# A change to a kernel

A Trainium2 kernel in raw Bass. Each change is traced through the code before it is run; then its result is given, and at the end why.

## The inputs

From the reference program:

~~~python
kernel_name = 'mk_gnn_resnorm_d4_gnn_r8_800c17'
~~~

The reference program's inputs, by name, type and shape:

~~~text
x: float32 [6250, 64]
src: int32 [206250]
dst: int32 [206250]
edge_attr_64: float32 [206250, 64]
edge_type_8: int32 [206250]
L0_gnn_w1: float32 [64, 64]
L0_gnn_b1: float32 [64]
L0_gnn_w2: float32 [64, 64]
L0_gnn_b2: float32 [64]
L1_gnn_fc_weight: float32 [8, 64, 64]
L1_gnn_attn_weight: float32 [8, 128, 1]
L2_gnn_eps: float32 [1]
L2_gnn_W1: float32 [64, 128]
L2_gnn_b1: float32 [128]
L2_gnn_W2: float32 [128, 64]
L2_gnn_b2: float32 [64]
L3_gnn_W_node: float32 [64, 64]
L3_gnn_W_edge: float32 [64, 64]
L3_gnn_attn_query: float32 [4, 16]
L3_gnn_attn_key: float32 [4, 16]
L3_gnn_attn_edge: float32 [4, 16]
L3_gnn_bias: float32 [64]
~~~

## The kernel

This version passes the check below. Parts that the changes do not touch are left out, as marked.

~~~python
from contextlib import ExitStack
import itertools
import concourse.bass as bass
from concourse import mybir
F32 = mybir.dt.float32
BF16 = mybir.dt.bfloat16
I32 = mybir.dt.int32
ALU = mybir.AluOpType
ACT = mybir.ActivationFunctionType
AX = mybir.AxisListType.X
PE_ONLY = (mybir.EngineType.PE,)
P = 128
N = 6250
NB = -(-N // P)
NLAST = N - (NB - 1) * P
E = 206250
T = -(-E // P)
EP = T * P
G = -(-(T + NB - 1) // P)
V = G * P
VU = T + NB - 1
VP = V * P
# ... lines 23 to 28 left out
QUAD = 4
# ... lines 30 to 38 left out
D = 64
R = 8
H = 4
HD = D // H
AW = 68
BANK = 512
BPB = BANK // AW
PAIRS = -(-BPB // 2)
NG = NB // BPB
W1ROW = D + 1
W3ROW = H * (HD + 1) + H
# ... lines 50 to 53 left out
class Count:
    def __init__(self, sem):
        self.sem, self.n = sem, 0
    def on(self, ins, k=1):
        ins.then_inc(self.sem, k)
        self.n += k
        return self.n
class Before:
    def __init__(self, sync, pool, vector):
        self.sync, self.pool, self.vector = sync, pool, vector
class Beside:
# ... lines 65 to 70 stand in the diff
    def ps(name, shape, dt=F32):
        return ctx.enter_context(nc.psum_tensor(name, shape, dt))
    return sb, ps
def linked(engine, count):
    def link(ins):
        engine.wait_ge(count.sem, count.on(ins))
    return link
# ... lines 78 to 81 left out
def build(nc, x, src, dst, edge_attr, etype, w0a, b0a, w0b, b0b, fc, attn, eps2, w2a, b2a, w2b, b2b,
          wn, we, aq, ak, ae, bias3, out):
    with ExitStack() as whole:
        sb, _ = fresh(nc, whole)
        live = []
        def sem(name):
            live.append(nc.alloc_semaphore(name=name))
            return live[-1]
        def recycle():
            nc.all_engine_barrier()
            nc.clear_and_free_semaphores(live)
            nc.all_engine_barrier()
            live.clear()
        def dram(name, shape, dt=F32):
            return nc.dram_tensor(name, shape, dt, kind="Internal").ap()
        ident = sb("ident", [P, P])
        ones = sb("ones", [P, P])
        below = sb("below", [P, P])
        iota = sb("iota", [P, P])
# ... lines 101 to 115 left out
        runstart = sb("runstart", [P, NB], I32)
        in_scale = sb("in_scale", [P, NB])
        eps_s = sb("eps_s", [P, 1])
        xcur = sb("xcur", [P, NB, D])
        agg = sb("agg", [P, NB, AW])
        table0 = dram("table0", (NB * P, D))
        table1 = dram("table1", (NB * P * R, W1ROW))
        table2 = dram("table2", (NB * P, D))
        table3 = dram("table3", (NB * P, W3ROW))
# ... lines 125 to 128 left out
        spread1 = dram("spread1", (VP + 1, R))
        spread3 = dram("spread3", (VP + 1, H))
        nodes1 = dram("nodes1", (NB * P, R))
        nodes3 = dram("nodes3", (NB * P, H))
# ... lines 133 to 140 left out
        with ExitStack() as st:
            tsb, tps = fresh(nc, st)
# ... lines 143 to 153 left out
            after = tsb("after", [P, G, P])
# ... lines 155 to 170 left out
            deg = tsb("deg", [P, NB])
            root = tsb("root", [P, NB])
# ... lines 173 to 189 left out
            loaded = sem("loaded")
# ... lines 191 to 199 left out
            deg_ready = sem("deg_ready")
            root_ready = sem("root_ready")
            xs_ready = sem("xs_ready")
            xs_out = sem("xs_out")
            chain = Count(sem("setup_chain"))
# ... lines 205 to 228 left out
            with nc.Block() as block:
# ... lines 230 to 377 left out
                def _(act):
# ... lines 379 to 398 left out
                def _(pe):
# ... lines 400 to 453 left out
        def zero_sums(acc, summed):
            for b in range(NG):
                last = nc.tensor.matmul(acc[:, b * BANK:(b + 1) * BANK], zeros16[:, 0:P], zeros16[:], start=True, stop=True,
                                        skip_group_check=True)
# ... lines 458 to 470 stand in the diff
            zeroed = sem("zeroed")
            def sync(sp):
                sp.wait_ge(blank, 1)
                for table, cols in ((spread1, R), (spread3, H)):
                    rows = table[0:VP, :].rearrange("(p j) r -> p (j r)", p=P)
                    for n in range(cols):
                        sp.dma_start(rows[:, n * V:(n + 1) * V], zero[:]).then_inc(zeroed, 16)
                sp.wait_ge(zeroed, 16 * (R + H))
            def vector(dve):
                nc.vector.memset(zero[:], 0.0).then_inc(blank, 1)
            return sync, vector
        def edge_scores(tsb, tps):
# ... lines 483 to 497 left out
            chain = Count(sem("ve_chain"))
# ... lines 499 to 534 left out
            def keep(before):
                nc.vector.tensor_copy(part[:, before * C:(before + 1) * C], turn[:, W:W + C]).then_inc(unit_kept, 1)
            def vector(dve, i):
                for u in range(UNITS):
                    dve.wait_ge(turned, (i - 1) * UNITS + u + 1)
                    nc.vector.tensor_copy(feat_t[:], turn[:, 0:W]).then_inc(unit_kept, 1)
                    if u == 1:
                        dve.wait_ge(part_out, i * 16)
                    keep((u - 1) % UNITS)
# ... lines 544 to 571 left out
        def one_hots(act, neg, dist, hot, at, dist_ready, before, hot_ready):
# ... lines 573 to 575 left out
            for k in range(QUAD):
# ... lines 577 to 583 stand in the diff
                empty_sync, empty_vector = empty(tsb) if empty else (None, None)
# ... lines 585 to 589 left out
                acc = tps(f"acc_{tag}", [P, NG * BANK])
                chunk_ready = sem(f"chunk_ready_{tag}")
                gathered = [sem(f"gathered_{tag}_{s}") for s in range(SLOTS)]
                gathered_last = {k: sem(f"gathered_last_{tag}_{k}") for k in range(0, CH - (V - VU), QUAD)}
                dist_ready = sem(f"dist_ready_{tag}")
                hot_ready = sem(f"hot_ready_{tag}")
# ... lines 596 to 601 stand in the diff
                        def columns(i, s, first):
                            c = i * SLOTS + s
                            if not first:
                                act.wait_ge(summed, 1 + i * (BODY // QUAD) + (s + 1 - SLOTS) * CH // QUAD)
                            nc.scalar.copy(idx_c[:, s], src_tl[:, bass.ds(c * CH, CH)]).then_inc(chunk_ready, 1)
                            nc.scalar.copy(neg_c[:, s], neg_tl[:, bass.ds(c * CH, CH)]).then_inc(chunk_ready, 1)
                        def hots(i, s, first, end=CH):
                            act.wait_ge(chunk_ready, 2 * (i * SLOTS + s + 1))
                            for k in range(0, end, QUAD):
                                n = s * CH + k
                                if not (first and n < DEPTH):
                                    act.wait_ge(summed, 1 + i * (BODY // QUAD) + (n - DEPTH) // QUAD + 1)
# ... lines 614 to 624 left out
                        with act.Fori(2, ITERS) as i:
# ... lines 626 to 631 stand in the diff
                            for s in range(SLOTS):
                                want = held(pool, 2 * (i * SLOTS + s + 1))
                                pool.wait_ge(one, 1)
                                pool.wait_ge(chunk_ready, want)
                                last = s == SLOTS - 1 and end < CH
                                for k in range(end if last else CH):
                                    pool.indirect_dma_start(rows[:, s, k, 0:D], None, table, bass.IndirectOffsetOnAxis(idx_c[:, s, k:k + 1], 0))\
                                        .then_inc(gathered_last[k // QUAD * QUAD] if last else gathered[s], 16)
                        steps(pool, body)
                    @block.vector
                    def _(dve):
# ... lines 643 to 654 stand in the diff
                        pe.wait_ge(one, 1)
                        def body(i, first, end):
                            for s in range(SLOTS):
                                last = s == SLOTS - 1 and end < CH
                                _, at = nc.values_load_multi_w_load_instructions(
# ... lines 660 to 662 left out
                                for k in range(end if last else CH):
                                    n = s * CH + k
                                    if last and k % QUAD == 0:
                                        pe.wait_ge(gathered_last[k], 16 * QUAD)
                                    if more and not first:
                                        more.tensor(pe, i, n)
                                    if k % QUAD == 0:
                                        pe.wait_ge(hot_ready, i * (BODY // QUAD) + n // QUAD + 1)
                                    ins = add_visit(acc, at[k], hot[:, n % DEPTH], rows[:, s, k, :])
                                    if k % QUAD == QUAD - 1:
                                        ins.then_inc(summed, 1)
# ... lines 674 to 683 stand in the diff
            PIECE = 16
            LAST = (0, P // 2), (P // 2, 3 * P // 4), (3 * P // 4, VU - (G - 1) * P)
            with ExitStack() as st:
                tsb, tps = fresh(nc, st)
# ... lines 688 to 705 left out
                acc = tps(f"acc_{tag}", [P, NG * BANK])
                work = tps(f"work_{tag}", [P, BANK])
                if edge_scores is not None:
                    tile_c = tsb(f"tile_c_{tag}", [P, 2, 1], I32)
                    edge_c = tsb(f"edge_c_{tag}", [P, 2, P * heads])
                    edge_in = [sem(f"edge_in_{tag}_{s}") for s in range(2)]
# ... lines 712 to 718 left out
                gathered = [sem(f"gathered_{tag}_{s}") for s in range(2)]
                gathered_last = {q0: sem(f"gathered_last_{tag}_{q0}") for q0, _ in LAST[1:]}
# ... lines 721 to 736 left out
                summed = sem(f"summed_{tag}")
                one = sem(f"one_{tag}")
                warm = tsb(f"warm_{tag}", [P, 1])
# ... lines 740 to 761 left out
                with nc.Block() as block:
                    @block.scalar
                    def _(act):
# ... lines 765 to 802 left out
                    def _(pool):
# ... lines 804 to 821 left out
                    def _(sp):
                        if own_row is not None:
                            sp.dma_start(own_s, own_row.partition_broadcast(P)).then_inc(own_in, 16)
                        first_part.sync(sp)
                        for n in range(len(PARTS)):
                            sp.wait_ge(x_ready, n + 1)
                            done = result_out(sp, PARTS[n][0] * BPB, PARTS[n][1] * BPB, x_out)
                        sp.wait_ge(x_out, done)
# ... lines 830 to 845 left out
                            def link(ins):
                                done[0] += 1
                                ins.then_inc(chain_sem, 1)
                                dve.wait_ge(chain_sem, turn * LINKS + done[0])
# ... lines 850 to 950 left out
                    def _(pe):
# ... lines 952 to 956 left out
                        def body(g, u, uses, first, turn=None, q0=0, q1=P):
# ... lines 958 to 991 left out
                            for lo in range(q0, q1, CH):
                                at = places[lo] if lo in places else offsets(g, lo)
                                pe.wait_ge(msg_ready, g * (P // PIECE) + lo // PIECE + 1)
                                for k in range(lo, min(lo + CH, q1)):
                                    if k % QUAD == 0:
                                        pe.wait_ge(hot_ready, g * (P // QUAD) + k // QUAD + 1)
                                    ins = add_visit(acc, at[k - lo], hot[:, k % RING], msg[:, (k // PIECE) % 2, k % PIECE, :])
                                    if k % QUAD == QUAD - 1:
                                        ins.then_inc(summed, 1)
                        groups(pe, body)
        def normalise(tag, y, tmp, small, result_out=None):
            chain = Count(sem(f"norm_chain_{tag}"))
# ... lines 1004 to 1008 left out
            with nc.Block() as block:
                @block.vector
                def _(dve):
                    link = linked(dve, chain)
                    link(nc.vector.reduce_sum(mean, y[:], AX))
                    link(nc.vector.tensor_scalar(mean, mean, 1.0 / D, None, ALU.mult))
                    link(nc.vector.tensor_tensor(y[:], y[:], along(mean, D), ALU.subtract))
                    link(nc.vector.tensor_tensor(tmp[:], y[:], y[:], ALU.mult))
                    link(nc.vector.reduce_sum(var, tmp[:], AX))
                    nc.vector.tensor_scalar(var, var, 1.0 / D, EPS, ALU.mult, ALU.add).then_inc(var_ready, 1)
                    dve.wait_ge(std_ready, 1)
                    link(nc.vector.reciprocal(rstd, std))
                    nc.vector.tensor_tensor(xcur[:], y[:], along(rstd, D), ALU.mult).then_inc(x_ready, 1)
                @block.scalar
                def _(act):
                    act.wait_ge(var_ready, 1)
                    nc.scalar.sqrt(std, var).then_inc(std_ready, 1)
                @block.sync
                def _(sp):
                    if result_out is not None:
# ... lines 1029 to 1042 stand in the diff
                y = tsb(f"y_{tag}", [P, BPB, D])
                square = tsb(f"square_{tag}", [P, BPB, D])
# ... lines 1045 to 1048 left out
                stage, node = emit["buffers"](tsb)
                t_ps = tps(f"t_ps_{tag}", [P, BANK])
# ... lines 1051 to 1061 stand in the diff
                g_done = sem(f"g_done_{tag}")
                gt_ready = sem(f"gt_ready_{tag}")
# ... lines 1064 to 1070 left out
                z_kept = sem(f"z_kept_{tag}")
                staged = sem(f"staged_{tag}")
# ... lines 1073 to 1079 stand in the diff
                NODE_DONE = {b: ORDER.index((b, 0)) + 1 for b in range(BPB)}
                SIDES = slice(0, D), slice(D, P)
# ... lines 1082 to 1085 left out
                def groups(engine, body):
# ... lines 1087 to 1089 left out
                    for g in range(NG - AHEAD, NG):
                        body(g, False)
# ... lines 1092 to 1104 stand in the diff
                                emit["store"](sp, stage, g * BPB + b, b).then_inc(staged, 16)
                        groups(sp, body)
                        sp.dma_start(node_rows(nodes), node[:]).then_inc(nodes_out, 16)
                        sp.wait_ge(staged, 16 * NB)
# ... lines 1109 to 1114 stand in the diff
                            pool.indirect_dma_start(edges, bass.IndirectOffsetOnAxis(runstart[0:k, b:b + 1], 0), node[0:k, b, :], None)\
                                .then_inc(scattered, 16)
                        pool.wait_ge(scattered, 16 * NB)
                    @block.vector
                    def _(dve):
# ... lines 1120 to 1123 left out
                        def layer_norm(g):
                            done = [0]
                            def link(ins):
                                done[0] += 1
                                ins.then_inc(chain_sem, 1)
                                dve.wait_ge(chain_sem, g * LINKS + done[0])
# ... lines 1130 to 1140 left out
                            nc.vector.tensor_scalar(var, var, 1.0 / D, EPS, ALU.mult, ALU.add).then_inc(var_ready, 1)
# ... lines 1142 to 1148 left out
                        def body(g, first):
                            dve.wait_ge(tx_done, g + 1)
                            nc.vector.tensor_copy(x_t[:], t_ps[:, 0:PAIRS * P]).then_inc(xt_ready, 1)
                            if exists(g + 3):
                                inputs(h[:, 0:BPB], g + 3).then_inc(h_ready, 1)
                            if exists(g + 1):
                                layer_norm(g + 1)
                        if BPB % 2:
                            start = linked(dve, w_chain)
# ... lines 1158 to 1167 stand in the diff
                        layer_norm(0)
                        groups(dve, body)
                    @block.scalar
                    def _(act):
                        def keep(g, ms, first):
                            for m in ms:
# ... lines 1174 to 1177 left out
                                emit["keep"](z_ps[:, m % 3], half, stage, node, g * BPB + b, b).then_inc(z_kept, 1)
                        EARLY = range(0, PRODUCTS // 2)
                        LATE = range(PRODUCTS // 2, PRODUCTS)
                        def hidden_rows(g):
                            act.wait_ge(g_done, 2 * g + 2)
                            for n in range(2):
                                rs = slice(0, P) if hidden == P else SIDES[n]
                                nc.scalar.activation(g_t[rs, n, 0:WIDTHS[n]], g_ps[rs, n, 0:WIDTHS[n]], func, bias=ba[rs, 0:1]).then_inc(gt_ready, 1)
                        def root(g):
                            act.wait_ge(var_ready, g + 1)
                            nc.scalar.sqrt(std, var).then_inc(std_ready, 1)
                        def body(g, first):
                            if exists(g + 2):
                                hidden_rows(g + 2)
                            keep(g, EARLY, first)
# ... lines 1193 to 1209 stand in the diff
                            for j in range(PAIRS):
                                last = nc.tensor.transpose(t_ps[:, j * P:(j + 1) * P], h[:, 2 * j:2 * j + 2].rearrange("p b f -> p (b f)"), ident[:])
# ... lines 1212 to 1218 stand in the diff
                                    pe.wait_ge(z_kept, g * PRODUCTS + m - 2)
# ... lines 1220 to 1222 left out
                                lo, hi = split[half]
                                rs = SIDES[b % 2]
                                nc.tensor.matmul(z_ps[:, m % 3, 0:hi - lo], x_t[rs, b // 2 * P:(b // 2 + 1) * P], wsum[rs, lo:hi], start=True, stop=True)\
# ... lines 1226 to 1232 stand in the diff
                                nc.tensor.matmul(g_ps[to, n, 0:WIDTHS[n]], wa[SIDES[n], :], h_t[SIDES[n], 0:WIDTHS[n]], start=True, stop=True)\
# ... lines 1234 to 1240 stand in the diff
                                j = b // 2
                                ins = nc.tensor.matmul(o_ps[:, b % 2, j * D:(j + 1) * D], g_t[rs, b % 2, j * P:(j + 1) * P], wb[rs, :], start=True, stop=True)
                                if b >= BPB - 2:
# ... lines 1244 to 1250 stand in the diff
                            for j in range(PAIRS):
# ... lines 1252 to 1267 left out
        def target_rows(tag, cols, heads, nodes, edges, target, parts, by_relation):
            def make(tsb, tps, spare):
# ... lines 1270 to 1280 left out
                chain = Count(sem(f"spread_chain_{tag}"))
# ... lines 1282 to 1285 left out
                def sync(sp):
                    for k in range(parts):
                        at = slice(k * W, (k + 1) * W)
                        if k >= 1:
                            sp.wait_ge(part_ready, k)
                        sp.dma_start(starts[:], places[:, at, :]).then_inc(starts_in, 16)
                        if by_relation:
                            sp.dma_start(et_s[:], types[:, at]).then_inc(starts_in, 16)
                        if k >= 1:
                            sp.dma_start(out_places[:, :, (k - 1) * W:k * W], part).then_inc(part_out, 16)
                    sp.wait_ge(part_ready, parts)
                    sp.dma_start(out_places[:, :, (parts - 1) * W:V], part).then_inc(part_out, 16)
                    sp.wait_ge(part_out, 16 * parts)
                    for h in range(heads):
                        sp.dma_start(target[:, h].rearrange("q (g c) -> q g c", c=P), target_d[h].rearrange("(g q c) -> q g c", q=P, c=P)).then_inc(target_in, 16)
                def pool(pool):
                    pool.indirect_dma_start(first[:], None, nodes, bass.IndirectOffsetOnAxis(first_dst[:, 0:1], 0)).then_inc(first_in, 16)
                def vector(dve):
                    link = linked(dve, chain)
                    dve.wait_ge(first_in, 16)
                    for k in range(parts):
# ... lines 1307 to 1315 left out
                        if by_relation:
                            link(nc.vector.scalar_tensor_tensor(part[:, 0], et_s[:], 0.0, starts[:, :, 0], ALU.is_equal, ALU.mult))
                            for r in range(1, R):
                                link(nc.vector.scalar_tensor_tensor(pick, et_s[:], float(r), starts[:, :, r], ALU.is_equal, ALU.mult))
                                last = nc.vector.tensor_tensor(part[:, 0], part[:, 0], pick, ALU.add)
                                if r < R - 1:
                                    link(last)
                        last.then_inc(part_ready, 1)
# ... lines 1324 to 1379 stand in the diff
                link(nc.vector.reduce_sum(score_w[:, 0, :], prod[:], AX))
                link(nc.vector.tensor_tensor(prod[:], fc_s[:], at[:, :, D:2 * D], ALU.mult))
                link(nc.vector.reduce_sum(score_w[:, 1, :], prod[:], AX))
                for half in range(2):
                    to = wsum[:, half * (HALF + R):half * (HALF + R) + HALF].rearrange("p (r f) -> p r f", f=W1ROW)
                    rs = slice(half * R // 2, (half + 1) * R // 2)
                    link(nc.vector.tensor_copy(to[:, :, 0:D], fc_s[:, rs, :]))
                    link(nc.vector.tensor_copy(to[:, :, D], score_w[:, 0, rs]))
                return nc.vector.tensor_copy(wsum[:, HALF:HALF + R], score_w[:, 1, :])
            def keep1(z, half, stage, node, block, b):
                if half == 0:
                    nc.scalar.copy(node[:, bass.ds(block, 1), :], z[:, HALF:HALF + R].unsqueeze(1))
                return nc.scalar.copy(stage[:, b, half * HALF:(half + 1) * HALF], z[:, 0:HALF])
# ... lines 1393 to 1413 stand in the diff
            target = lsb("target1", [P, 1, V])
# ... lines 1415 to 1434 stand in the diff
            node3 = lsb("node3", [P, NB, H])
            KEY = H * (HD + 1)
            def w3_load(sp, loaded):
                for n in range(2):
# ... lines 1439 to 1446 stand in the diff
                    link(nc.vector.tensor_tensor(prod3[:], wn_s[:], att_s[:, n], ALU.mult))
                    last = nc.vector.reduce_sum(wsum[:, KEY + n * H:KEY + (n + 1) * H], prod3[:].rearrange("p (h d) -> p h d", h=H), AX)
                    if n == 0:
                        link(last)
                return last
            def keep3(z, half, stage, node, block, b):
                heads = z[:, 0:KEY].rearrange("p (h d) -> p h d", h=H)
                nc.scalar.copy(stage[:, b, 0:KEY].rearrange("p (h d) -> p h d", h=H)[:, :, 0:HD], heads[:, :, 0:HD])
                nc.scalar.copy(node[:, bass.ds(block, 1), :], z[:, KEY + H:KEY + 2 * H].unsqueeze(1))
                return nc.scalar.copy(stage[:, b, KEY:KEY + H], z[:, KEY:KEY + H])
# ... lines 1457 to 1476 stand in the diff
                if b1 == NB:
# ... lines 1478 to 1495 left out
        args.append(nc.dram_tensor(name, a.shape, mybir.dt.from_np(a.dtype), kind="ExternalInput").ap())
# ... lines 1497 to 1499 left out
~~~

## The check

Each version is built for the chip and then run in the instruction-level simulator with its race detector on. The run must end, and the outputs must be finite and agree with the reference within bounds. A version can fail by a data race, a semaphore race, a deadlock, NaN or inf, wrong values, a read of memory that it has not written, or a refusal by the build. The simulator fills memory that was never written with NaN and refuses most reads of bytes that still belong to an earlier tile.

## Change 1, to the kernel above

~~~diff
--- before.py
+++ after.py
@@ -65,6 +65,10 @@
     def __init__(self, sync, vector_first, vector, vector_last, tensor, tensor_last):
         self.sync, self.vector_first, self.vector, self.vector_last = sync, vector_first, vector, vector_last
         self.tensor, self.tensor_last = tensor, tensor_last
+class Weights:
+    def __init__(self, sync, vector, wa, ba, wb, bb, wsum):
+        self.sync, self.vector = sync, vector
+        self.wa, self.ba, self.wb, self.bb, self.wsum = wa, ba, wb, bb, wsum
 def fresh(nc, ctx):
     def sb(name, shape, dt=F32):
         return ctx.enter_context(nc.sbuf_tensor(name, shape, dt))
@@ -458,13 +462,11 @@
             last.then_inc(summed, 1)
         def add_visit(acc, at, hot, row):
             return nc.tensor.matmul(acc[:, bass.ds(at, row.shape[-1])], hot, row, start=False, stop=True, skip_group_check=True)
-        def keep_sums(dve, acc, summed, kept, width, visits=VU):
-            dve.wait_ge(summed, 1 + visits // QUAD)
-            for b in range(NG):
-                nc.vector.tensor_copy(agg[:, b * BPB:(b + 1) * BPB, 0:width],
-                                      acc[:, b * BANK:b * BANK + BPB * AW].rearrange("p (b f) -> p b f", f=AW)[:, :, 0:width])\
-                    .then_inc(kept, 1)
-            dve.wait_ge(kept, NG)
+        SUMS_BY_ACT = 3
+        def keep_sums(copy, acc, kept, banks):
+            for b in banks:
+                copy(agg[:, b * BPB:(b + 1) * BPB, 0:D + 1],
+                     acc[:, b * BANK:b * BANK + BPB * AW].rearrange("p (b f) -> p b f", f=AW)[:, :, 0:D + 1]).then_inc(kept, 1)
         def empty_spreads(tsb):
             zero = tsb("zero", [P, V])
             blank = sem("zero_blank")
@@ -577,7 +579,7 @@
                 nc.scalar.activation(dist[:, u, k], iota[:], ACT.Abs, bias=neg[:, k:k + 1]).then_inc(dist_ready, 1)
             act.wait_ge(dist_ready, before * QUAD + QUAD)
             nc.scalar.activation(hot[:, at:at + QUAD], dist[:, u], ACT.Relu, bias=ones[:, 0:1], scale=-1.0).then_inc(hot_ready, 1)
-        def gather_sum(tag, table, beside=None, empty=None):
+        def gather_sum(tag, table, weights, func, beside=None, empty=None, degrees=None):
             with ExitStack() as st:
                 tsb, tps = fresh(nc, st)
                 more = beside(tsb, tps) if beside else None
@@ -596,6 +598,19 @@
                 summed = sem(f"summed_{tag}")
                 kept = sem(f"kept_{tag}")
                 one = sem(f"one_{tag}")
+                warm = tsb(f"warm_{tag}", [P, 1])
+                if degrees:
+                    deg = tsb("in_deg", [P, NB])
+                    root = tsb("in_root", [P, NB])
+                    total = tsb("total", [P, NB])
+                    count_ps = tps("count_ps", [P, 2, P])
+                    deg_ready = sem("in_deg_ready")
+                    root_ready = sem("in_root_ready")
+                    counts_ready = sem("counts_ready")
+                    counts_done = sem("counts_done")
+                    degree_of = acc[:].rearrange("p (n x) -> p n x", x=BANK)[:, :, 0:BPB * AW].rearrange("p n (b f) -> p n b f", f=AW)[:, :, :, D]
+                    def by_bank(a):
+                        return a.rearrange("p (n b) -> p n b", b=BPB)
                 with nc.Block() as block:
                     @block.scalar
                     def _(act):
@@ -626,6 +641,13 @@
                             body(i, False, False)
                         for s in range(1, SLOTS):
                             hots(ITERS - 1, s, False, CH if s < SLOTS - 1 else CH - (V - VU))
+                        if degrees:
+                            nc.scalar.sqrt(warm[:], ones[:, 0:1])
+                            act.wait_ge(deg_ready, 1)
+                            nc.scalar.sqrt(root[:], deg[:]).then_inc(root_ready, 1)
+                        act.wait_ge(summed, 1 + VU // QUAD)
+                        keep_sums(nc.scalar.copy, acc, kept, range(NG - SUMS_BY_ACT, NG))
+                        nc.scalar.activation(warm[:], ones[:, 0:1], func)
                     @block.gpsimd
                     def _(pool):
                         def body(i, first, end):
@@ -643,12 +665,23 @@
                         nc.vector.memset(rows[:, :, :, D:D + 1], 1.0).then_inc(one, 1)
                         if empty:
                             empty_vector(dve)
+                        weights.vector(dve)
                         if more:
                             more.vector_first(dve)
                             with dve.Fori(1, ITERS) as i:
                                 more.vector(dve, i)
                             more.vector_last(dve)
-                        keep_sums(dve, acc, summed, kept, D + 1)
+                        dve.wait_ge(summed, 1 + VU // QUAD)
+                        if degrees:
+                            nc.vector.tensor_scalar(by_bank(deg[:]), degree_of, 1.0, None, ALU.max).then_inc(deg_ready, 1)
+                            nc.vector.tensor_copy(by_bank(total[:]), degree_of).then_inc(counts_ready, 1)
+                        keep_sums(nc.vector.tensor_copy, acc, kept, range(NG - SUMS_BY_ACT))
+                        if degrees:
+                            dve.wait_ge(root_ready, 1)
+                            nc.vector.reciprocal(in_scale[:], root[:]).then_inc(kept, 1)
+                            dve.wait_ge(counts_done, 1)
+                            nc.vector.tensor_copy(degrees[:], count_ps[:, :, 0:NB]).then_inc(kept, 1)
+                        dve.wait_ge(kept, NG + (2 if degrees else 0))
                     @block.tensor
                     def _(pe):
                         zero_sums(acc, summed)
@@ -674,10 +707,17 @@
                         steps(pe, body)
                         if more:
                             more.tensor_last(pe)
-                    if empty:
-                        block.sync(empty_sync)
-                    if more:
-                        block.sync(more.sync)
+                        if degrees:
+                            pe.wait_ge(counts_ready, 1)
+                            nc.tensor.matmul(count_ps[:, 0, 0:NB], below[:], total[:], start=True, stop=True)
+                            nc.tensor.matmul(count_ps[:, 1, 0:NB], ones[:], total[:], start=True, stop=True).then_inc(counts_done, 1)
+                    @block.sync
+                    def _(sp):
+                        weights.sync(sp)
+                        if empty:
+                            empty_sync(sp)
+                        if more:
+                            more.sync(sp)
         def attend(tag, table, idx_tl, row, width, score_at, heads, target, curve, before_first, result_out, own_row=None, edge_scores=None):
             sums = width if heads == 1 else heads * (HD + 1)
             part = sums // heads
@@ -1029,14 +1069,32 @@
                         sp.wait_ge(x_ready, 1)
                         n = result_out(sp, x_out)
                         sp.wait_ge(x_out, n)
-        def node_layer(tag, w_in, b_in, w_out, b_out, hidden, func, inputs, cols, split, nodes, edges, emit, make_weights):
+        def weights_of(tag, lsb, w_in, b_in, w_out, b_out, hidden, cols, load, compute):
+            wa = lsb(f"wa_{tag}", [P, hidden])
+            ba = lsb(f"ba_{tag}", [P, 1])
+            wb = lsb(f"wb_{tag}", [P, D])
+            bb = lsb(f"bb_{tag}", [P, D])
+            wsum = lsb(f"wsum_{tag}", [P, cols])
+            loaded = sem(f"weights_{tag}")
+            proj_in = sem(f"proj_in_{tag}")
+            chain = Count(sem(f"weights_chain_{tag}"))
+            def sync(sp):
+                for n in range(2):
+                    sp.dma_start(wa[n * D:(n + 1) * D, :], w_in).then_inc(loaded, 16)
+                for n in range(P // hidden):
+                    sp.dma_start(ba[n * hidden:(n + 1) * hidden, :], b_in.unsqueeze(1)).then_inc(loaded, 16)
+                    sp.dma_start(wb[n * hidden:(n + 1) * hidden, :], w_out).then_inc(loaded, 16)
+                sp.dma_start(bb[:], b_out.partition_broadcast(P)).then_inc(loaded, 16)
+                load(sp, proj_in)
+            def vector(dve):
+                link = linked(dve, chain)
+                link(compute(dve, link, proj_in, wsum))
+                dve.wait_ge(loaded, 16 * (3 + 2 * (P // hidden)))
+            return Weights(sync, vector, wa, ba, wb, bb, wsum)
+        def node_layer(tag, weights, hidden, func, inputs, split, nodes, edges, emit, run_starts=None):
             with ExitStack() as st:
                 tsb, tps = fresh(nc, st)
-                wa = tsb(f"wa_{tag}", [P, hidden])
-                ba = tsb(f"ba_{tag}", [P, 1])
-                wb = tsb(f"wb_{tag}", [P, D])
-                bb = tsb(f"bb_{tag}", [P, D])
-                wsum = tsb(f"wsum_{tag}", [P, cols])
+                wa, ba, wb, bb, wsum = weights.wa, weights.ba, weights.wb, weights.bb, weights.wsum
                 h = tsb(f"h_{tag}", [P, 2 * PAIRS, D])
                 h_t = tsb(f"h_t_{tag}", [P, PAIRS * P])
                 g_t = tsb(f"g_t_{tag}", [P, 2, PAIRS * P])
@@ -1051,11 +1109,10 @@
                 g_ps = tps(f"g_ps_{tag}", [P, 2, BANK])
                 o_ps = tps(f"o_ps_{tag}", [P, 2, BANK])
                 z_ps = tps(f"z_ps_{tag}", [P, 3, BANK])
-                loaded = sem(f"weights_{tag}")
-                proj_in = sem(f"proj_in_{tag}")
                 w_chain = Count(sem(f"w_chain_{tag}"))
+                starts_ready = sem(f"starts_ready_{tag}")
                 chain_sem = sem(f"chain_{tag}")
-                w_ready = sem(f"w_ready_{tag}")
+                stage_ready = sem(f"stage_ready_{tag}")
                 h_ready = sem(f"h_ready_{tag}")
                 t_done = sem(f"t_done_{tag}")
                 ht_ready = sem(f"ht_ready_{tag}")
@@ -1073,7 +1130,6 @@
                 nodes_out = sem(f"nodes_out_{tag}")
                 scattered = sem(f"scattered_{tag}")
                 S = len(split)
-                LOADED = 16 * (3 + 2 * (P // hidden))
                 PRODUCTS = BPB * S
                 ORDER = [(b, m) for j in range(PAIRS) for m in range(S) for b in (2 * j, 2 * j + 1) if b < BPB]
                 DONE = {b: ORDER.index((b, S - 1)) + 1 for b in range(BPB)}
@@ -1092,13 +1148,6 @@
                 with nc.Block() as block:
                     @block.sync
                     def _(sp):
-                        for n in range(2):
-                            sp.dma_start(wa[SIDES[n], :], w_in).then_inc(loaded, 16)
-                        for n in range(P // hidden):
-                            sp.dma_start(ba[n * hidden:(n + 1) * hidden, :], b_in.unsqueeze(1)).then_inc(loaded, 16)
-                            sp.dma_start(wb[n * hidden:(n + 1) * hidden, :], w_out).then_inc(loaded, 16)
-                        sp.dma_start(bb[:], b_out.partition_broadcast(P)).then_inc(loaded, 16)
-                        make_weights["load"](sp, proj_in)
                         def body(g, first):
                             for b in range(BPB):
                                 sp.wait_ge(z_kept, g * PRODUCTS + DONE[b])
@@ -1109,6 +1158,8 @@
                         sp.wait_ge(nodes_out, 16)
                     @block.gpsimd
                     def _(pool):
+                        if run_starts:
+                            pool.wait_ge(starts_ready, 1)
                         for b in range(NB):
                             k = P if b < NB - 1 else NLAST
                             pool.wait_ge(z_kept, b // BPB * PRODUCTS + NODE_DONE[b % BPB])
@@ -1158,10 +1209,11 @@
                             start(nc.vector.memset(h[:, BPB:], 0.0))
                             start(nc.vector.memset(xg[:, BPB:], 0.0))
                         inputs(h[:, 0:BPB], 0).then_inc(h_ready, 1)
+                        if run_starts:
+                            run_starts(linked(dve, w_chain), tsb).then_inc(starts_ready, 1)
                         turn(0)
-                        emit["ones"](linked(dve, w_chain), stage)
-                        make_weights["compute"](dve, linked(dve, w_chain), proj_in, tsb, wsum).then_inc(w_ready, 1)
-                        dve.wait_ge(loaded, LOADED)
+                        if emit["ones"]:
+                            emit["ones"](stage).then_inc(stage_ready, 1)
                         inputs(h[:, 0:BPB], 1).then_inc(h_ready, 1)
                         turn(1)
                         inputs(h[:, 0:BPB], 2).then_inc(h_ready, 1)
@@ -1193,17 +1245,17 @@
                             if exists(g + 1):
                                 root(g + 1)
                             keep(g, LATE, first)
-                        act.wait_ge(loaded, LOADED)
                         hidden_rows(0)
                         hidden_rows(1)
                         root(0)
-                        act.wait_ge(w_ready, 1)
+                        if emit["ones"]:
+                            act.wait_ge(stage_ready, 1)
                         groups(act, body)
                     @block.tensor
                     def _(pe):
                         def turn(g):
                             want = held(pe, g + 1)
-                            pe.wait_ge(loaded, LOADED)
+                            pe.wait_ge(h_ready, 1)
                             pe.wait_ge(h_ready, want)
                             if not (isinstance(g, int) and g < 3):
                                 pe.wait_ge(xt_ready, g - 2)
@@ -1212,7 +1264,7 @@
                             last.then_inc(t_done, 1)
                         def project(g, first):
                             want = held(pe, g + 1)
-                            pe.wait_ge(w_ready, 1)
+                            pe.wait_ge(h_ready, 1)
                             pe.wait_ge(xt_ready, want)
                             for m in range(PRODUCTS):
                                 if m >= 3:
@@ -1226,7 +1278,7 @@
                                     .then_inc(z_done, 1)
                         def into_hidden(g):
                             want = held(pe, g + 1)
-                            pe.wait_ge(loaded, LOADED)
+                            pe.wait_ge(h_ready, 1)
                             pe.wait_ge(ht_ready, want)
                             for n in range(2):
                                 to = slice(0, P) if hidden == P else SIDES[n]
@@ -1234,7 +1286,7 @@
                                     .then_inc(g_done, 1)
                         def out_of_hidden(g):
                             want = held(pe, 2 * g + 2)
-                            pe.wait_ge(loaded, LOADED)
+                            pe.wait_ge(h_ready, 1)
                             pe.wait_ge(gt_ready, want)
                             for b in range(BPB):
                                 rs = slice(0, P) if hidden == P else SIDES[b % 2]
@@ -1244,7 +1296,7 @@
                                     ins.then_inc(o_done, 1)
                         def body(g, first):
                             want = held(pe, g + 1)
-                            pe.wait_ge(loaded, LOADED)
+                            pe.wait_ge(h_ready, 1)
                             pe.wait_ge(x_ready, want)
                             if exists(g + 2):
                                 pe.wait_ge(ht_ready, g + 3)
@@ -1324,56 +1376,16 @@
                     dve.wait_ge(target_in, 16 * heads)
                 return Before(sync, pool, vector)
             return make
-        gather_sum("l0", table0, empty=empty_spreads)
-        with ExitStack() as st:
-            tsb, tps = fresh(nc, st)
-            deg = tsb("in_deg", [P, NB])
-            root = tsb("in_root", [P, NB])
-            count_ps = tps("count_ps", [P, 2, BANK])
-            total = tsb("total", [P, NB])
-            upto = tsb("upto", [P, NB])
-            deg_done = sem("in_deg_done")
-            deg_ready = sem("in_deg_ready")
-            root_ready = sem("in_root_ready")
-            counts_ready = sem("counts_ready")
-            counts_done = sem("counts_done")
-            chain = Count(sem("runstart_chain"))
-            with nc.Block() as block:
-                @block.vector
-                def _(dve):
-                    link = linked(dve, chain)
-                    nc.vector.tensor_copy(total[:], agg[:, :, D]).then_inc(counts_ready, 1)
-                    nc.vector.tensor_scalar(deg[:], agg[:, :, D], 1.0, None, ALU.max).then_inc(deg_ready, 1)
-                    dve.wait_ge(counts_done, 1)
-                    link(nc.vector.tensor_copy(total[:], count_ps[:, 1, 0:NB]))
-                    link(nc.vector.tensor_tensor_scan(upto[:], ones[:, 0:NB], total[:], 0.0, ALU.mult, ALU.add))
-                    link(nc.vector.tensor_tensor(upto[:], upto[:], total[:], ALU.subtract))
-                    link(nc.vector.tensor_tensor(upto[:], upto[:], count_ps[:, 0, 0:NB], ALU.add))
-                    link(nc.vector.scalar_tensor_tensor(upto[:], iota[:, 0:NB], float(P), upto[:], ALU.mult, ALU.add))
-                    link(nc.vector.tensor_scalar(total[:], agg[:, :, D], 0.0, float(VP), ALU.is_equal, ALU.mult))
-                    link(nc.vector.tensor_tensor(upto[:], upto[:], total[:], ALU.max))
-                    link(nc.vector.tensor_copy(runstart[:], upto[:]))
-                    dve.wait_ge(root_ready, 1)
-                    link(nc.vector.reciprocal(in_scale[:], root[:]))
-                @block.scalar
-                def _(act):
-                    act.wait_ge(deg_ready, 1)
-                    nc.scalar.sqrt(root[:], deg[:]).then_inc(root_ready, 1)
-                @block.tensor
-                def _(pe):
-                    pe.wait_ge(counts_ready, 1)
-                    nc.tensor.matmul(count_ps[:, 0, 0:NB], below[:], total[:], start=True, stop=True)
-                    nc.tensor.matmul(count_ps[:, 1, 0:NB], ones[:], total[:], start=True, stop=True).then_inc(counts_done, 1)
-        recycle()
         with ExitStack() as layer:
             lsb, _ = fresh(nc, layer)
             node1 = lsb("node1", [P, NB, R])
             HALF = R // 2 * W1ROW
+            counts = lsb("counts", [P, 2, NB])
             def w1_load(sp, loaded):
                 for n in range(2):
                     sp.dma_start(fc_s[n * D:(n + 1) * D], fc.rearrange("r i o -> i r o")).then_inc(loaded, 16)
                 sp.dma_start(attn_s[:], attn.rearrange("r k o -> (r k o)").partition_broadcast(P)).then_inc(loaded, 16)
-            def w1_compute(dve, link, loaded, tsb, wsum):
+            def w1_compute(dve, link, loaded, wsum):
                 dve.wait_ge(loaded, 48)
                 at = attn_s[:].rearrange("p (r k) -> p r k", r=R)
                 link(nc.vector.tensor_tensor(prod[:], fc_s[:], at[:, :, 0:D], ALU.mult))
@@ -1393,21 +1405,32 @@
             def mean_sum(h, g):
                 return nc.vector.tensor_tensor(h, agg[:, bass.ds(g * BPB, BPB), 0:D],
                                                in_scale[:, bass.ds(g * BPB, BPB)].unsqueeze(2).broadcast_to([P, BPB, D]), ALU.mult)
+            def run_starts(link, tsb):
+                empty = tsb("empty", [P, NB])
+                upto = tsb("upto", [P, NB])
+                link(nc.vector.tensor_tensor_scan(upto[:], ones[:, 0:NB], counts[:, 1], 0.0, ALU.mult, ALU.add))
+                link(nc.vector.tensor_tensor(upto[:], upto[:], counts[:, 1], ALU.subtract))
+                link(nc.vector.tensor_tensor(upto[:], upto[:], counts[:, 0], ALU.add))
+                link(nc.vector.scalar_tensor_tensor(upto[:], iota[:, 0:NB], float(P), upto[:], ALU.mult, ALU.add))
+                link(nc.vector.tensor_scalar(empty[:], agg[:, :, D], 0.0, float(VP), ALU.is_equal, ALU.mult))
+                link(nc.vector.tensor_tensor(upto[:], upto[:], empty[:], ALU.max))
+                return nc.vector.tensor_copy(runstart[:], upto[:])
+            table1_v = table1.rearrange("(b p r) f -> b p (r f)", p=P, r=R)
+            weights = weights_of("l0", lsb, w0a, b0a, w0b, b0b, D, 2 * HALF + R, w1_load, w1_compute)
             with ExitStack() as st:
                 tsb, _ = fresh(nc, st)
                 fc_s = tsb("fc_s", [P, R, D])
                 attn_s = tsb("attn_s", [P, R * 2 * D])
                 prod = tsb("prod1", [P, R, D])
                 score_w = tsb("score_w", [P, 2, R])
-                table1_v = table1.rearrange("(b p r) f -> b p (r f)", p=P, r=R)
-                node_layer("l0", w0a, b0a, w0b, b0b, D, ACT.Gelu, mean_sum,
-                        2 * HALF + R, ((0, HALF + R), (HALF + R, 2 * HALF + R)), nodes1, spread1,
-                        dict(buffers=lambda tsb: (tsb("stage1", [P, BPB, 2 * HALF]), node1),
-                             ones=lambda link, stage: None,
-                             keep=keep1,
-                             store=lambda sp, stage, block, b: sp.dma_start(
-                                 table1_v[bass.ds(block, 1)].rearrange("o p f -> (o p) f"), stage[:, b])),
-                        dict(load=w1_load, compute=w1_compute))
+                gather_sum("l0", table0, weights, ACT.Gelu, empty=empty_spreads, degrees=counts)
+            node_layer("l0", weights, D, ACT.Gelu, mean_sum, ((0, HALF + R), (HALF + R, 2 * HALF + R)), nodes1, spread1,
+                       dict(buffers=lambda tsb: (tsb("stage1", [P, BPB, 2 * HALF]), node1),
+                            ones=None,
+                            keep=keep1,
+                            store=lambda sp, stage, block, b: sp.dma_start(
+                                table1_v[bass.ds(block, 1)].rearrange("o p f -> (o p) f"), stage[:, b])),
+                       run_starts)
             def store_table2(sp, b0, b1, done):
                 sp.dma_start(node_rows(table2)[:, b0:b1], xcur[:, b0:b1]).then_inc(done, 16)
                 return 32
@@ -1415,20 +1438,6 @@
             attend("a1", table1, idx1_tl, W1ROW, W1ROW + 1, D, 1, target,
                    lambda s: nc.vector.tensor_scalar(s, s, 0.0, None, ALU.max),
                    target_rows("l1", R, 1, nodes1, spread1, target, 2, True), store_table2)
-        recycle()
-        gather_sum("l2", table2, edge_scores)
-        with ExitStack() as st:
-            tsb, tps = fresh(nc, st)
-            eps_in = sem("eps_in")
-            eps_done = Count(sem("eps_done"))
-            with nc.Block() as block:
-                @block.sync
-                def _(sp):
-                    sp.dma_start(eps_s[:], eps2.partition_broadcast(P)).then_inc(eps_in, 16)
-                @block.vector
-                def _(dve):
-                    dve.wait_ge(eps_in, 16)
-                    linked(dve, eps_done)(nc.vector.tensor_scalar(eps_s[:], eps_s[:], 1.0, None, ALU.add))
         recycle()
         with ExitStack() as layer:
             lsb, _ = fresh(nc, layer)
@@ -1439,8 +1448,10 @@
                     sp.dma_start(wn_s[n * D:(n + 1) * D, :], wn).then_inc(loaded, 16)
                 for n, a in enumerate((ak, aq)):
                     sp.dma_start(att_s[:, n], a.rearrange("h d -> (h d)").partition_broadcast(P)).then_inc(loaded, 16)
-            def w3_compute(dve, link, loaded, tsb, wsum):
-                dve.wait_ge(loaded, 16 * 4)
+                sp.dma_start(eps_s[:], eps2.partition_broadcast(P)).then_inc(loaded, 16)
+            def w3_compute(dve, link, loaded, wsum):
+                dve.wait_ge(loaded, 16 * 5)
+                link(nc.vector.tensor_scalar(eps_s[:], eps_s[:], 1.0, None, ALU.add))
                 link(nc.vector.memset(wsum[:], 0.0))
                 link(nc.vector.tensor_copy(wsum[:, 0:KEY].rearrange("p (h d) -> p h d", h=H)[:, :, 0:HD], wn_s[:].rearrange("p (h d) -> p h d", h=H)))
                 for n in range(2):
@@ -1457,20 +1468,21 @@
             def own_and_sum(h, g):
                 return nc.vector.scalar_tensor_tensor(h, xcur[:, bass.ds(g * BPB, BPB), :], eps_s[:, 0:1],
                                                       agg[:, bass.ds(g * BPB, BPB), 0:D], ALU.mult, ALU.add)
+            table3_v = table3.rearrange("(b p) f -> b p f", p=P)
+            hidden = w2a.shape[1]
+            weights = weights_of("l2", lsb, w2a, b2a, w2b, b2b, hidden, KEY + 2 * H, w3_load, w3_compute)
             with ExitStack() as st:
                 tsb, _ = fresh(nc, st)
                 wn_s = tsb("wn_s", [P, D])
                 att_s = tsb("att_s", [P, 2, D])
                 prod3 = tsb("prod3", [P, D])
-                table3_v = table3.rearrange("(b p) f -> b p f", p=P)
-                node_layer("l2", w2a, b2a, w2b, b2b, w2a.shape[1], ACT.Relu, own_and_sum,
-                        KEY + 2 * H, ((0, KEY + 2 * H),), nodes3, spread3,
-                        dict(buffers=lambda tsb: (tsb("stage3", [P, BPB, W3ROW]), node3),
-                             ones=lambda link, stage: link(nc.vector.memset(stage[:], 1.0)),
-                             keep=keep3,
-                             store=lambda sp, stage, block, b: sp.dma_start(
-                                 table3_v[bass.ds(block, 1)].rearrange("o p f -> (o p) f"), stage[:, b])),
-                        dict(load=w3_load, compute=w3_compute))
+                gather_sum("l2", table2, weights, ACT.Relu, edge_scores)
+            node_layer("l2", weights, hidden, ACT.Relu, own_and_sum, ((0, KEY + 2 * H),), nodes3, spread3,
+                       dict(buffers=lambda tsb: (tsb("stage3", [P, BPB, W3ROW]), node3),
+                            ones=lambda stage: nc.vector.memset(stage[:], 1.0),
+                            keep=keep3,
+                            store=lambda sp, stage, block, b: sp.dma_start(
+                                table3_v[bass.ds(block, 1)].rearrange("o p f -> (o p) f"), stage[:, b])))
             def store_out(sp, b0, b1, done):
                 whole = min(b1, NB - 1)
                 sp.dma_start(out[b0 * P:whole * P, :].rearrange("(b p) f -> p b f", p=P), xcur[:, b0:whole, :]).then_inc(done, 16)
~~~

### Trace

1. Hunks in order.
- New class `Weights`: a carrier of tiles plus `sync` and `vector`.
- `keep_sums` takes a copy function and a list of banks; the wait on `summed` moves to its callers; ACT takes banks 4..6 and DVE banks 0..3.
- `gather_sum` gains `weights, func, degrees`, tile `warm`, tiles `in_deg`, `in_root`, `total`, PSUM `count_ps [P,2,P]` and four semaphores.
- Its ACT tail gets the square root, three bank copies and a table warm-up. DVE gets the weights, degrees and counts, PE two matmuls, and SP one combined body.
- `weights_of` holds the weight DMAs and the computation, with tiles in `lsb`.
- `node_layer` loses its weight loads, `loaded`, `w_ready` and `LOADED`; it gains `starts_ready` and `stage_ready`; PE waits become `h_ready >= 1`.
- The degree block, the eps block and two `recycle()` calls go; `run_starts`, `counts` and a fifth DMA in `w3_load` arrive; both `gather_sum` calls move inside the layers.

2. Constants: N=6250 gives NB=49, T=1612, G=13, V=1664, VU=1660; BPB=7, NG=7, PAIRS=4. `summed` ends at 1 + 1660/4 = 416. The new waits `summed, 1 + VU // QUAD` ask for exactly 416 on both ACT and DVE, so PE has finished every accumulation before either reads `acc`.

3. `kept`: DVE copies banks 0,1,2,3 (+4), ACT banks 4,5,6 (+3), and with degrees the reciprocal (+1) and the copy of `count_ps` (+1). Total 9 against `NG + 2` = 9; in l2 7 against 7. Only the full total is waited for, so which engine increments first does not matter.

4. PSUM: `acc` is 7 x 2 KiB = 14 KiB, 7 of the 8 banks; `count_ps` is 2*128*4 = 1 KiB of data and takes the bank left over in l0, where `beside` is None. Each 49-column output stays in bank 7. Does the second `start=True` ruin the first result? The Trainium skill, on PSUM, says the start flag clears bits over the bank and not data; nothing accumulates afterwards, and DVE reads after `counts_done`. In l2 `degrees` is None, so `edge_scores` keeps the last bank.

5. `degree_of` has shape [128,7,7], strides 512 and 68, at column 64; `by_bank(deg[:])` is [128,7,7]. Bank n, block b maps to node block 7n+b, the same map as the copies into `agg`. A DVE read across several banks is allowed on trn2, by the skill's advanced details.

6. Handshake of the degree path. DVE after `summed` 416: `tensor_scalar` -> `deg_ready`; `tensor_copy` to `total` -> `counts_ready`; bank copies; wait `root_ready`. ACT finishes its hots, waits `deg_ready`, writes `root`, then copies. PE waits `counts_ready`, writes `count_ps`, raises `counts_done`. No member waits for something behind its own wait, so there is no cycle. `total` is now written once, hence PE reads stable bytes.

7. Do ACT and DVE meet in a bank? ACT is released by `deg_ready`, after the first strided read only. The second read, `tensor_copy(by_bank(total[:]), degree_of)`, covers banks 0..6, and nothing orders it before ACT's copies of banks 4..6. Both are reads, so no byte is raced. On silicon the skill says simultaneous reads of one bank by two engines do collide. By its cost formulas DVE needs about (120+49)/0.96 = 176 ns, while ACT must first run a square root of (224+49)/1.2, about 227 ns, plus a semaphore hop. Overlap is unlikely in time but not excluded by any wait. This remains open as a possible bank conflict.

8. `warm` in l0 is written by `nc.scalar.sqrt(warm[:], ...)` and again by `nc.scalar.activation(warm[:], ..., func)`, with no wait on the first. Is that a write-write race? Both are ACT instructions; the skill describes the ScalarE queue as strict FIFO, with root's square root and three bank copies between them, and no instruction reads `warm`. Its measured same-engine hazard is a read after a write, absent here. What the detector says of such a pair is not shown; small risk.

9. Weights. l0: hidden 64, P//hidden = 2, DMAs 2 + 4 + 1 = 7, wait 16*(3+4) = 112 = 7*16. `proj_in` 48 = 3 DMAs. For hidden 128 the count is 5 against 3+2. In l2, `w3_load` issues 2 + 2 + 1 = 5, against `16 * 5`; all must land before `eps_s` is incremented. `link(compute(...))` waits for the final write of `wsum`. The other instructions inside `w1_compute` keep their links, so each read of `prod` or `score_w` follows a wait.

10. Do the closures find their tiles? `fc_s`, `attn_s`, `prod`, `score_w`, and for l2 `wn_s`, `att_s`, `prod3`, are assigned before the `gather_sum` call that runs `weights.sync` and `weights.vector`. They are freed after its block, and `node_layer` reads only `wa, ba, wb, bb, wsum`, which live in `lsb`.

11. SP order in l0: weight DMAs without waits, then `empty_sync` waiting for `blank`. DVE memsets the ones column and `zero` before `weights.vector`, so SP is released. In l2 DVE waits only for weight DMAs before `vector_first`; SP issues those before `more.sync`. No cycle.

12. Removed waits in `node_layer`. `loaded` and `w_ready` protected tiles now written in the earlier block, with DVE's waits done before it ended. `h_ready >= 1` is met by the first `inputs`; the data waits (`want`) stay. For l2, `stage_ready` follows the memset of `stage` and ACT waits for it before `groups`. For l0 `ones=None` skips both sides.

13. `run_starts`: `counts[:,0]` and `counts[:,1]` are copied under `kept`; `empty` comes from `agg[:, :, D]`, also kept. Scan, subtract, add, offset and max are the old arithmetic with links, and operands moved from PSUM to SBUF. The last copy raises `starts_ready`; Pool waits for it before using `runstart`. `in_scale` is complete before `mean_sum` reads it.

14. Recycling: gather and node semaphores now live together under distinct names (`weights_chain_l0` against `w_chain_l0`, `in_deg_ready`, `stage_ready_l0`). `recycle()` still stands between `attend("a1")` and the l2 layer, clearing the shared table. The full semaphore count and the SBUF total need left-out lines; l0 gather gains roughly 13 KiB and l0 attend about 3 KiB, a residual build risk.

15. Weighing. The counts, handshakes, tile lifetimes and arithmetic close. The riskiest new access is the split read of `acc` by ACT and DVE: against PE it is closed by `summed` 416, and between the engines the copies take disjoint banks, leaving only the read-read overlap of step 7. Next are the double write of `warm` and the unseen space total. None is a certain fault; the forecast is that the version passes.

Verdict before the run: it passes the check (chance of passing: 73 in 100).

### Result

The version failed with a data race.

~~~text
PsumBankConflict: PSUM bank conflict (core 0): Activation READ(acc_l0) and the earlier DVE READ(acc_l0) both use PSUM bank 4, partitions 0-31, and nothing orders them: the earlier instruction is DVE instruction #212 and engine Activation is only synchronized with DVE instructions through #211.
Prior Instruction I-2238 : DVE TensorCopy out=[dt.float32@total_set:[[49, 128], [1, 49]]] in=[dt.float32@acc_l0_set+64:[[3584, 128], [512, 7], [68, 7]]]  update:S[counts_ready]++1
Current Instruction I-1581 : ACT TensorCopy wait:S[summed_l0]>=416 out=[dt.float32@agg_set+1904:[[3332, 128], [68, 7], [1, 65]]] in=[dt.float32@acc_l0_set+2048:[[3584, 128], [68, 7], [1, 65]]]  update:S[kept_l0]++1
~~~

## Trying a fix

Step 7 found this fault. DVE #212, the `total` copy that raises `counts_ready`, reads bank 4 of `acc_l0`, while `deg_ready` orders Activation only through #211. Activation must wait for `counts_ready` before its bank copies; the l2 call has no such read.

~~~diff
--- before.py
+++ after.py
@@ -646,4 +646,5 @@
                             act.wait_ge(deg_ready, 1)
                             nc.scalar.sqrt(root[:], deg[:]).then_inc(root_ready, 1)
+                            act.wait_ge(counts_ready, 1)
                         act.wait_ge(summed, 1 + VU // QUAD)
                         keep_sums(nc.scalar.copy, acc, kept, range(NG - SUMS_BY_ACT, NG))
~~~

Both strided DVE reads now finish before Activation touches banks 4 to 6, and the later DVE copies stay in banks 0 to 3. DVE raises `counts_ready` before it waits for `root_ready`, so no cycle arises, and the count stays at one increment with both waits asking for 1. Remaining risks are the unordered double write of `warm` and faults in later layers that this stop hid; a pass is the likelier outcome. Chance of passing: 74 in 100.

The patched version failed with a data race.

~~~text
RaceCondition: Single-core race (core 0)
WRITE(warm_l0) without proper synchronization with prior op WRITE(warm_l0) which is Activation instruction #2298, but this WRITE is only synchronized with Activation instructions through #2297.
Prior Instruction I-1577 : ACT Activation out=[dt.float32@warm_l0_set:[[1, 128], [1, 1]]] in=[dt.float32@ones_set:[[128, 128], [1, 1]], 0, 1, 0] func=ActivationFunctionType.Sqrt 
Current Instruction I-1585 : ACT Activation out=[dt.float32@warm_l0_set:[[1, 128], [1, 1]]] in=[dt.float32@ones_set:[[128, 128], [1, 1]], 0, 1, 0] func=ActivationFunctionType.Gelu 
~~~

### A second try, on top of the first

The bank conflict is gone, so the first cause and its patch held; a second fault that it hid now shows, the one left as a small risk in step 8. Both instructions named are Activation's: the prior one, #2298, is the `Sqrt` into `warm_l0`, and the current one is the closing `Gelu` activation into the same column. Activation is synchronized with its own instructions only through #2297. The change added both writes, and the `Sqrt` raises no semaphore; the waits between them concern DVE and PE. Queue order alone does not satisfy the detector. The repair must order the writes or part them. Nothing reads `warm`, so a column for each suffices and needs no further semaphore. In l2 only the closing write runs, so no pair arises there.

~~~diff
--- before.py
+++ after.py
@@ -599,5 +599,5 @@
                 kept = sem(f"kept_{tag}")
                 one = sem(f"one_{tag}")
-                warm = tsb(f"warm_{tag}", [P, 1])
+                warm = tsb(f"warm_{tag}", [P, 2])
                 if degrees:
                     deg = tsb("in_deg", [P, NB])
@@ -643,5 +643,5 @@
                             hots(ITERS - 1, s, False, CH if s < SLOTS - 1 else CH - (V - VU))
                         if degrees:
-                            nc.scalar.sqrt(warm[:], ones[:, 0:1])
+                            nc.scalar.sqrt(warm[:, 1:2], ones[:, 0:1])
                             act.wait_ge(deg_ready, 1)
                             nc.scalar.sqrt(root[:], deg[:]).then_inc(root_ready, 1)
@@ -649,5 +649,5 @@
                         act.wait_ge(summed, 1 + VU // QUAD)
                         keep_sums(nc.scalar.copy, acc, kept, range(NG - SUMS_BY_ACT, NG))
-                        nc.scalar.activation(warm[:], ones[:, 0:1], func)
+                        nc.scalar.activation(warm[:, 0:1], ones[:, 0:1], func)
                     @block.gpsimd
                     def _(pool):
~~~

The `Sqrt` writes column 1 and the closing activation column 0, so the two writes share no byte and need no order. No semaphore or wait is added; `warm` grows by 4 bytes per partition, which is small against the space total that the build already accepted. The wait on `counts_ready` stays. What remains is a fault in the rest of l0, in `attend` or in l2, which this stop may hide; a pass is more likely than not. Chance of passing: 76 in 100.

The patched version passed the check.

The run confirms both patches together: the wait on `counts_ready` makes the order that the bank rule asks for, and the two columns of `warm` leave the two writes no common byte; the patched version was not run on a chip. The cure gives up only the overlap of Activation's first bank copies with DVE's second strided read. Neither hunk was shown to be the smallest one, and no other printed place needs mending.

## Why change 1 failed

Two reads of one PSUM bank and quadrant by different engines need an order between them, since the Trainium skill's PSUM page counts read against read as a collision. Before the change DVE alone evacuated `acc`, and the degree block read its counts from `agg` in SBUF, so no second engine read those banks; the writes of PE came before, under `summed`.

The second fault has its own rule: two Activation writes to the same bytes need a wait or an explicit drain between them, or separate bytes, in the detector's eyes, even with an in-order queue and with no reader. Before the change `gather_sum` had no `warm` tile.

A chip would be harmed by the first fault if the reads overlap: the skill reports an error status and mostly wrong data for colliding readers. Whether they overlap in time here is not run. No instruction printed reads `warm`, so no printed result depends on which of its writes lands last; the two columns answer the detector and change no printed result.

The trace in hindsight. Step 7 found the exact pair and wrote that "nothing orders it before ACT's copies of banks 4..6". It then weighed the gap by a timing estimate, called overlap unlikely and left the step open; step 15 let the forecast pass with "None is a certain fault", which both messages contradict. The check asks for an order, and the waits on ACT gave none. The same step cites the collision of reads, so the rule was already in hand and should have settled the verdict.

Step 8 asked the right question about the double write of `warm` and called it a small risk, leaning on the queue order and on the absence of a reader. The first try's run refused that pair, so this doubt was a fault as well. The step had itself noted "no wait on the first", and either a wait or a column for each write would have closed it.

The counts of steps 2 and 3 (416, 9, 7) hold against the code.

To carry over. When evacuation of a PSUM tile is split between ACT and DVE, list every access to each bank by either engine, strided reads across all banks included, and require an order between any two by different engines on one bank and 32-partition quadrant; an estimate of time does not replace it. For this check, two writes to the same bytes of a scratch tile in SBUF need care even on one engine: order them by a completion wait or an explicit drain, or give each its own bytes.
